# A change to a kernel

A Trainium2 kernel in raw Bass. Each change is traced through the code before it is run; then its result is given, and at the end why.

## The inputs

From the reference program:

~~~python
kernel_name = 'mk_gnn_preln_d4_gnn_r8_3bf275'
~~~

The reference program's inputs, by name, type and shape:

~~~text
x: float32 [6250, 64]
src: int32 [200000]
dst: int32 [200000]
edge_type_8: int32 [200000]
edge_weight: float32 [200000]
L0_gnn_w1: float32 [64, 64]
L0_gnn_b1: float32 [64]
L0_gnn_w2: float32 [64, 64]
L0_gnn_b2: float32 [64]
L1_gnn_W1: float32 [128, 64]
L1_gnn_b1: float32 [64]
L1_gnn_W2: float32 [64, 64]
L1_gnn_b2: float32 [64]
L2_gnn_W_self: float32 [64, 64]
L2_gnn_b_self: float32 [64]
L2_gnn_W_neigh: float32 [64, 64]
L2_gnn_b_neigh: float32 [64]
L3_gnn_basis1: float32 [4, 64, 64]
L3_gnn_comp1: float32 [8, 4]
L3_gnn_root1: float32 [64, 64]
L3_gnn_bias1: float32 [64]
L3_gnn_basis2: float32 [4, 64, 64]
L3_gnn_comp2: float32 [8, 4]
L3_gnn_root2: float32 [64, 64]
L3_gnn_bias2: float32 [64]
~~~

## The kernel

This version passes the check below. Parts that the changes do not touch are left out, as marked.

~~~python
import concourse.bass as bass
from concourse import mybir
from contextlib import ExitStack
N = 6250
E = 200000
D = 64
T = 8
NB = 4
P = 128
J = 50
NPAD = P * J
ST = 2
GH = 2
G = ST * GH
SH = P * GH
SC = ST * SH
K = 8
KD = 4
NI = -(-E // (SC * K))
NS = NI * K
EP = NS * SC
EH = EP // ST
NCH = NS * G
AW = D + T
JG = 10
NG = J // JG
# ... lines 27 to 31 left out
ROUND = 1.5 * 2.0 ** 23
# ... lines 33 to 37 left out
NGRP = -(-(NC + NPAD // WN) // P)
TP = NGRP * P
BS = P // WN
# ... lines 41 to 46 stand in the diff
               edge_w1, edge_b1, edge_w2, edge_b2,
               self_wT, self_b, neigh_wT, neigh_b,
               basis1, comp1, root1, bias1, basis2, comp2, root2, bias2, out):
    f32, f16, bf16, i32 = mybir.dt.float32, mybir.dt.float16, mybir.dt.bfloat16, mybir.dt.int32
    ALU = mybir.AluOpType
    ACT = mybir.ActivationFunctionType
    AX = mybir.AxisListType
    tab = nc.dram_tensor("node_table", [NPAD, D], f32).ap()
    ytab = nc.dram_tensor("typed_table", [NPAD * T, D], f32).ap()
    spread = nc.dram_tensor("spread_table", [EP + NPAD, AW], f32).ap()
    scans = nc.dram_tensor("scan_rows", [EP, D], f32).ap()
# ... lines 58 to 63 stand in the diff
            return ctx.enter_context(nc.sbuf_tensor(name, shape, dt))
        def sem(name):
            return ctx.enter_context(nc.semaphore(name))
        src_i = sb("src_i", [P, NCH + K * G], i32)
        srct_i = sb("srct_i", [P, NCH + K * G], i32)
        wgt_inv = sb("wgt_inv", [P, 2 * NCH])
        wgt_s, inv_s = wgt_inv[:, 0:NCH], wgt_inv[:, NCH:2 * NCH]
        keep0 = wgt_inv[:, 0:TP // 2].bitcast(bf16)
        hi_s = sb("hi_s", [P, NCH], f16)
        lo_s = sb("lo_s", [P, NCH], f16)
        xs = sb("xs", [P, J, D])
        hs = sb("hs", [P, J, D])
        ws = sb("ws", [P, J, D])
        big = sb("big", [P, 2 * J * D + J * AW])
# ... lines 78 to 91 left out
            return t[:, :, :].rearrange("p j d -> p (j d)")[:, n * w:n * w + w]
        dst_e, fa = part(es, 0), part(es, 1)
        fb, typ_e = part(rs, 0), part(rs, 1)
# ... lines 95 to 102 stand in the diff
        iota_r = sb("iota_r", [P, CW, HQ], f16)
        ones16 = sb("ones16", [P, 1], bf16)
# ... lines 105 to 107 left out
        pair = sb("pair", [P, ST])
# ... lines 109 to 118 left out
        idx = sb("idx", [P, K, G], i32)
        gat = sb("gat", [P, K, GH, ST, D])
        flags = sb("flags", [P, 2, KD, SH], bf16)
        keep = flags[:, 0, :, :]
        typb = flags[:, 1, :, :]
# ... lines 124 to 129 stand in the diff
        row_k = sb("row_superchunk", [P, J])
        cross = sb("cross", [P, J])
# ... lines 132 to 134 left out
        oh = sb("oh", [P, 2, HB // HQ, P, HQ], f16)
        ol = sb("ol", [P, 2, HB // HQ, CW, HQ], f16)
# ... lines 137 to 160 left out
        fil, fit, tpr, hsm, zed = (shared[:, a:a + c].rearrange("p (b n) -> p b n", b=2)
# ... lines 162 to 170 left out
        def bank(n, w=512):
            return ps[:, 512 * n:512 * n + w]
# ... lines 173 to 183 left out
        s_v = sem("vector_chain")
# ... lines 185 to 194 left out
        s_sel = sem("slot_rows_spread")
# ... lines 196 to 214 left out
        s_bbk = sem("block_scans_transposed_back")
        s_srw = sem("slot_rows_kept")
# ... lines 217 to 222 stand in the diff
        s_pre = sem("partition_prefix_summed")
        s_endi = sem("end_index_ready")
# ... lines 225 to 228 left out
        s_gat = [sem(f"rows_gathered{k}") for k in range(K)]
        s_scl = sem("rows_scaled")
        s_turn = sem("rows_transposed")
# ... lines 232 to 234 left out
        s_dump = [sem(f"scan_rows_dumped{h}") for h in range(KD // 2)]
        s_keep = [sem(f"keep_loaded{h}") for h in range(KD // 2)]
        s_axe = [sem(f"spread_rows_loaded{h}") for h in range(KD // 2)]
# ... lines 238 to 246 left out
        s_zed = sem("edge_mlp_rectified")
        s_wsum = sem("inverse_counts_summed")
        s_wev = sem("inverse_counts_kept")
# ... lines 250 to 266 left out
        MLP = 1
        PADDED = [s for s in range(NS - K, NS) if EH + s * SH >= E]
# ... lines 269 to 272 left out
        def nth(q):
            return q - 1
# ... lines 275 to 307 left out
        def since(eng, semaphore, value):
            if not isinstance(value, int) or value > 0:
                eng.wait_ge(semaphore, value)
        def steps(eng, count, per, body, lag=0, tail=0):
# ... lines 312 to 322 left out
        def eights(eng, body, lag=0, tail=0):
# ... lines 324 to 333 left out
            for n in range(lag):
                unit(NI, n, lambda m, n=n: m > n)
        def lagged(c, n, lag):
            return (c if n >= lag else c - 1), (n - lag) % K
        def flags_loaded(q, h, i):
            return 32 * (nth(q) * NI + (NI if q > MLP else 0) + i)
        def dense(eng, body, trail):
            def unit(g):
                body(g, lambda m: not isinstance(g, int) or g >= m, lambda m: not isinstance(g, int) or g + m < NGRP)
# ... lines 343 to 346 left out
            for g in range(NGRP - 2, NGRP):
                unit(g)
# ... lines 349 to 357 stand in the diff
        n_w = 2 * len(bd) + len(bias) + 2 + 6
        block = ctx.enter_context(nc.Block())
        @block.sync
        def _(sp):
            sp.dma_start(src_i[:, 0:NCH], src).then_inc(s_edge, 16)
            sp.dma_start(fst[:, :].bitcast(i32).unsqueeze(2),
# ... lines 364 to 377 left out
            sp.dma_start(keep0[0:AW, :], keep_d.rearrange("g u -> (g u)")[None, :].to_broadcast([AW, TP])).then_inc(s_kpl, 16)
            sp.wait_ge(s_zs, 1)
            for n, (w, b) in {"g1": (gcn_w1, gcn_b1), "g2": (gcn_w2, gcn_b2),
# ... lines 381 to 385 left out
                if b is not None:
                    sp.dma_start(bias[n][:, :], b[None, :].to_broadcast([P, D])).then_inc(s_w, 16)
            for h in range(ST):
                sp.dma_start(eb2[D * h:D * h + D, :], edge_b2[:, None]).then_inc(s_w, 16)
            for n, (ba, co) in enumerate(((basis1, comp1), (basis2, comp2))):
                for h in range(2):
                    sp.dma_start(bas[n][D * h:D * h + D, :, :], ba.rearrange("b i o -> i b o")).then_inc(s_w, 16)
                sp.dma_start(com[n][:, :, :], co[None, :, :].to_broadcast([P, T, NB])).then_inc(s_w, 16)
            for t in range(ST):
                for a in range(4):
                    n = 4 * t + a
# ... lines 397 to 402 stand in the diff
            sp.dma_start(ax, sums_d[0:NPAD, :].rearrange("(p j) d -> p j d", j=J)).then_inc(s_ax, 16)
            sp.dma_start(wgt_s, wgt).then_inc(s_wgt, 16)
            def table(q, rows):
                for g in range(NG):
                    c = slice(g * JG, g * JG + JG)
                    sp.wait_ge(s_tabrdy, (q - 1) * NG + g + 1)
                    sp.dma_start(tab.rearrange("(p j) d -> p j d", j=J)[:, c, :], rows[:, c, :]).then_inc(s_tab, 16)
            def typed_table(m):
                rows = ytab.rearrange("(p j t) d -> p j (t d)", j=J, t=T)
                for y in range(J // 5):
                    c = 5 * y + 5
                    sp.wait_ge(s_ya, m * J + c)
                    sp.dma_start(rows[:, 5 * y:c, :], ysl[:, y % 2, :, :]).then_inc(s_yd[y % 2], 16)
            def load_flags(s, h, n_rows, w):
                slots = keep8[:, KD * h:KD * h + KD, :] if n_rows == 1 else flags[:, :, 2 * h:2 * h + 2, :]
                for n in range(ST):
                    row = flags_d[0:n_rows, bass.ds(n * EH + s * SH, w * SH)][None, :, :].to_broadcast([D, n_rows, w * SH])
                    if n_rows == 1:
                        to = slots[D * n:D * n + D, :, :].rearrange("d k n -> d (k n)").unsqueeze(1)
                    else:
                        to = slots[D * n:D * n + D, :, :, :].rearrange("d r k n -> d r (k n)")
                    sp.dma_start(to, row).then_inc(s_keep[h], 16)
            def load_spread(s, h):
# ... lines 426 to 432 stand in the diff
                    if q == MLP:
                        load_flags(2 * h, h, 2, 2)
                        load_spread(2 * h, h)
                    else:
                        load_flags(KD * h, h, 1, KD)
                def within(s):
                    return not isinstance(s, int) or s < NS
                def step(s, c, n, live):
                    if q != MLP and n % KD == 0 and live(KD) and within(s + KD):
                        sp.wait_ge(s_scan, nth(q) * NS + s)
                        load_flags(s + KD, 1 - n // KD, 1, KD)
                    if q == MLP and n % 2 == 0 and within(s + KD):
                        sp.wait_ge(s_axc, s + 2)
                        load_spread(s + KD, n // 2 % 2)
# ... lines 447 to 452 stand in the diff
                sp.dma_start(mid[:, :], scans[MIDROW:MIDROW + 1, :].to_broadcast([P, D])).then_inc(s_mid, 16)
            table(1, ws)
            edge_pass(1)
            table(2, hs)
# ... lines 457 to 461 left out
            for g in range(NG):
                c = slice(g * JG, g * JG + JG)
                sp.wait_ge(s_fin, g + 1)
                sp.dma_start(out.rearrange("(p j) d -> p j d", j=J)[:, c, :], ws[0:N // J, c, :]).then_inc(s_out, 16)
            for h in range(KD // 2):
# ... lines 467 to 469 left out
        def _(pool):
            loose = {"allow_small_or_imprecise_dtypes": True}
# ... lines 472 to 477 stand in the diff
            nc.gpsimd.memset(ones16[:, :], 1.0)
            nc.gpsimd.memset(zeroes[:, :], 0.0)
            nc.gpsimd.memset(ones[:, :], 1.0).then_inc(s_iota, 1)
            nc.gpsimd.memset(ident[:, :], 0.0)
            nc.gpsimd.memset(lower[:, :], 0.0).then_inc(s_const, 1)
            pool.wait_ge(s_const, 1)
            nc.gpsimd.affine_select(out=ident[:, :], in_=ident[:, :], compare_op=ALU.not_equal, fill=1.0,
                                    base=0, pattern=[[-1, P]], channel_multiplier=1)
            nc.gpsimd.affine_select(out=lower[:, :], in_=lower[:, :], compare_op=ALU.is_ge, fill=1.0,
                                    base=0, pattern=[[-1, P]], channel_multiplier=1).then_inc(s_const, 1)
# ... lines 488 to 504 left out
            def sums(rows, result):
                w = D // 2
                while w:
                    to = ws[:, :, 0:w] if w > 1 else result.unsqueeze(2)
                    follow(nc.gpsimd.tensor_tensor(to, rows[:, :, 0:w], rows[:, :, w:2 * w], ALU.add))
                    rows, w = ws, w // 2
# ... lines 511 to 532 left out
            def gather_chunks(x):
                nc.gpsimd.indirect_dma_start(chk[:, :], None, ctab[:, :],
                                             bass.IndirectOffsetOnAxis(ap=chunk_i[:, x:x + 1], axis=0)).then_inc(s_chk, 16)
# ... lines 536 to 540 left out
            for b in range(2):
                pool.wait_ge(s_ctd[b], 16 * 2 * ST)
# ... lines 543 to 551 left out
            def edge_pass(q):
                table = tab if q < 3 else ytab
                if q < 3:
                    pool.wait_ge(s_tab, 16 * q * NG)
# ... lines 556 to 558 left out
                def step(s, c, k, live):
                    pool.wait_ge(s_idx, nth(q) * IDXF + s + 1)
                    since(pool, s_turn, nth(q) * NS + s - (K - 1))
                    pool.sem_inc(s_go_pool, 1)
# ... lines 563 to 568 stand in the diff
                eights(pool, step, tail=1)
                for h in range(KD // 2):
                    pool.wait_ge(s_dump[h], 32 * NI * q)
                if q == MLP:
                    pool.wait_ge(s_endi, 1)
                for j in range(J):
                    nc.gpsimd.indirect_dma_start(es[:, j, :], None, scans[:, :],
                                                 bass.IndirectOffsetOnAxis(ap=end_i[:, j:j + 1], axis=0)
                                                 ).then_inc(s_ends[j // JG], 16)
            pool.wait_ge(s_zero, 16 * zero_parts)
            for j in range(J):
                if j % JG == 0:
                    pool.wait_ge(s_sprd, j // JG + 1)
                nc.gpsimd.indirect_dma_start(spread[:, :], bass.IndirectOffsetOnAxis(ap=start_i[:, j:j + 1], axis=0),
# ... lines 583 to 586 left out
        def _(act):
# ... lines 588 to 599 left out
            def keep_transposed(name, g):
# ... lines 601 to 603 left out
                nc.scalar.copy(tsl[:, c % 2, :], wide(c % 2)).then_inc(s_lc, 1)
            def typed(m, g, some=range(JG)):
                for j in range(g * JG + some[0], g * JG + some[-1] + 1):
# ... lines 607 to 609 left out
                    nc.scalar.copy(ysl[:, y % 2, j % 5, :], bank(4 + j % 2)).then_inc(s_ya, 1)
            def group(g):
                return slice(g * JG, g * JG + JG)
            def edge_pass(q):
                lag = 3 if q == MLP else 1
                def step(s, c, n, live):
                    b, k = n % 2, n % KD
                    if q == MLP and live(0):
                        act.wait_ge(s_axe[k // 2], 16 * (c * 2 + n // KD + 1))
                        since(act, s_turn, nth(q) * NS + s - 1)
                        for to, first in ((axf, 0), (axl, T)):
                            last = nc.scalar.copy(to[:, b, :, :, :].rearrange("p g t d -> p t g d"),
                                                  axe[:, k, :, :, first:first + D])
                        last.then_inc(s_axc, 1)
                    if q == MLP and live(1):
                        act.wait_ge(s_hsum, s)
# ... lines 626 to 636 stand in the diff
                        act.wait_ge(s_back, nth(q) * NS + s - lag + 1)
                        since(act, s_dump[k1 // 2], 16 * (nth(q) * NI * 2 + c1 * 2 + n1 // KD))
                        nc.scalar.copy(dmp[:, k1, :, :, :],
                                       bank(2 + k1 % 2, G * D).rearrange("p (g t d) -> p t g d", g=GH, t=ST)
                                       ).then_inc(s_evac, 1)
                        if k1 % 2:
                            act.wait_ge(s_evac, nth(q) * NS + s - lag + 1)
                            act.dma_start(scans[bass.ds((s - lag - 1) * SC, 2 * SC), :].rearrange("(p r) d -> p (r d)", p=P),
# ... lines 645 to 648 left out
            for n in range(4 * ST):
                for g in range(GH):
                    m = GH * n + g
                    act.wait_ge(s_ctt, m + 1)
                    since(act, s_ctd[n % 2], 16 * (n // 2))
# ... lines 654 to 659 stand in the diff
                act.wait_ge(s_kt, g + 1)
                if live:
                    act.wait_ge(s_soh, 8 * g + 4 * h - 4)
                nc.scalar.copy(keys[:, :, h * BS:h * BS + BS],
                               bank(6, 3 * P).rearrange("p (f u) -> p f u", f=3)[:, :, h * BS:h * BS + BS]).then_inc(s_key, 1)
            def keep_slot_rows(b, h, live):
                act.wait_ge(s_bbk, b + 1)
                if live is not None:
                    act.wait_ge(s_slot[h], 16 * live)
                nc.scalar.copy(srw[:, h, :], bank(7, AW)).then_inc(s_srw, 1)
# ... lines 670 to 693 left out
            for t in range(NG + 2):
# ... lines 695 to 700 left out
                if t < NG:
                    act.wait_ge(s_le, PLAIN.index(("g1", t)) + 1)
                    nc.scalar.activation(hs[:, group(t), :], hs[:, group(t), :], ACT.Gelu).then_inc(s_go, 1)
# ... lines 704 to 733 left out
        def _(dve):
            v = nc.vector
            chained, roots = [0], [0]
            def link(ins):
                chained[0] += 1
                ins.then_inc(s_v, 1)
                dve.wait_ge(s_v, chained[0])
# ... lines 741 to 748 left out
            def rows(a, n=J):
# ... lines 750 to 771 left out
            def end_rows(q, g):
                c = group(g)
                dve.wait_ge(s_mid, 16 * q)
                link(v.tensor_tensor(share[:, :, :], rows(mid, JG), cols(cross[:, c], JG), ALU.mult))
                dve.wait_ge(s_ends[g], 16 * JG * q)
                link(v.tensor_tensor(es[:, c, :], es[:, c, :], share[:, :, :], ALU.max if q == MLP else ALU.add))
            def split(f, q, r):
                link(v.tensor_scalar(q, f, 1.0 / J, -(J - 1) / (2.0 * J), ALU.mult, ALU.add))
                link(v.tensor_scalar(q, q, ROUND, None, ALU.add))
                link(v.tensor_scalar(q, q, ROUND, None, ALU.subtract))
                link(v.scalar_tensor_tensor(out=r, in0=q, scalar=-float(J), in1=f, op0=ALU.mult, op1=ALU.add))
            dve.wait_ge(s_edge, 16)
            link(v.tensor_copy(fa, src_i[:, 0:NCH]))
# ... lines 785 to 790 stand in the diff
            dve.wait_ge(s_iota, 1)
            def onehots(to, ids, vals):
                n, w = vals.shape[0], ids.shape[1]
                return v.tensor_tensor(to, ids.unsqueeze(1).to_broadcast([n, HB // HQ, w, HQ]),
                                       vals.rearrange("p (q i) -> p q i", i=HQ).unsqueeze(2).to_broadcast([n, HB // HQ, w, HQ]),
                                       ALU.is_equal)
            def step_onehots(ahead):
                b = ahead
                link(v.tensor_scalar(fst_k[:, :], fst[:, :], -float(ahead), None, ALU.add))
                link(v.tensor_scalar(fst_g[:, 0:CK], fst_k[:, :], 1.0 / P, -(P - 1) / (2.0 * P), ALU.mult, ALU.add))
                link(v.tensor_scalar(fst_g[:, 0:CK], fst_g[:, 0:CK], ROUND, None, ALU.add))
                link(v.tensor_scalar(fst_g[:, 0:CK], fst_g[:, 0:CK], ROUND, None, ALU.subtract))
                link(v.scalar_tensor_tensor(out=fst_u[:, 0:CK], in0=fst_g[:, 0:CK], scalar=-float(P), in1=fst_k[:, :],
# ... lines 804 to 841 left out
            dve.wait_ge(s_sel, 1)
# ... lines 843 to 861 left out
            dve.wait_ge(s_ctt, GH * 4 * ST)
# ... lines 863 to 868 left out
            def fill_index(q):
                v.tensor_copy(idx[:, :, :].rearrange("p k g -> p (k g)"), idx_tab[q][:, 0:K * G]).then_inc(s_idx, K)
# ... lines 871 to 877 left out
            def typed_weights():
                for n in range(2):
# ... lines 880 to 883 left out
                    for h in range(2):
                        half = slice(D * h, D * h + D)
                        last = v.tensor_reduce(out=wz[n][half, h, :].rearrange("p (t o) -> p t o", t=T),
                                               in_=wprod[half, :, :, :].rearrange("p t b o -> p t o b"),
                                               axis=AX.X, op=ALU.add)
                    link(last)
            def mask_sources(g):
                dve.wait_ge(s_chk, 16 * (g + 1))
                since(dve, s_kt, g)
                v.scalar_tensor_tensor(out=klm[:, :], in0=chk[:, 0:CH], scalar=sc_w[:, bass.ds(g, 1)], in1=chk[:, CH:2 * CH],
                                       op0=ALU.is_equal, op1=ALU.mult).then_inc(s_klm, 1)
# ... lines 895 to 914 left out
            def group_of_steps(g, live, more):
                for n in range(8):
# ... lines 917 to 928 left out
                    if n % 4 == 2 and live(1):
                        scan_block(2 * g + h - 2, h, is_at(g, 1) and h == 0, live(2))
                    if n % 4 == 3 and (live(1) or h):
                        sum_terms(2 * g + h - 1, 1 - h, live(2) or live(1) and h)
            def last_blocks():
                scan_block(2 * NGRP - 2, 0, False, True)
# ... lines 935 to 942 stand in the diff
                    v.tensor_copy(fil[:, 1, SH - 1:SH], bank(6, 1))
                    link(v.tensor_copy(fit[:, 1, SH - 1:SH], ps[:, 512 * 6 + 1:512 * 6 + 2]))
                def step(s, c, n, live):
                    b = n % 2
# ... lines 947 to 952 stand in the diff
                                            scale[:, bass.ds(s * G, G)].unsqueeze(2).to_broadcast([P, G, D]),
                                            ALU.mult).then_inc(s_scl, 1)
                    if q == MLP and live(0):
                        dve.wait_ge(s_turn, nth(q) * NS + s + 1)
                        dve.wait_ge(s_keep[n // 2 % 2], flags_loaded(q, n // 2 % 2, c * 2 + n // KD + 1))
                        since(dve, s_fil, s)
                        v.tensor_tensor_scan(fil[:, b, :], keep[:, n % KD, :], bank(4 + b, SH),
                                             fil[:, 1 - b, SH - 1:SH], ALU.mult, ALU.add)
                        v.tensor_tensor_scan(fit[:, b, :], keep[:, n % KD, :], bank(4 + b)[:, SH:2 * SH],
                                             fit[:, 1 - b, SH - 1:SH], ALU.mult, ALU.add).then_inc(s_fil, 1)
                        dve.wait_ge(s_fil, s + 1)
                        since(dve, s_mlp, s - 1)
                        v.tensor_tensor(hsm[:, b, :], bank(b, SH), fil[:, b, :], ALU.add).then_inc(s_hsum, 1)
                        since(dve, s_wsum, s - 1)
                        v.scalar_tensor_tensor(out=tpr[:, b, :], in0=typb[:, n % KD, :], scalar=typc[:, 0:1],
                                               in1=fit[:, b, :], op0=ALU.is_equal, op1=ALU.mult
                                               ).then_inc(s_tpr, 1)
                    if live(1):
                        c1, n1 = lagged(c, n, 1)
                        if q == MLP:
                            dve.wait_ge(s_zed, s)
                            values, kept, op = zed[:, 1 - b, :], keep[:, n1 % KD, :], ALU.max
                        else:
                            dve.wait_ge(s_turn, nth(q) * NS + s)
                            dve.wait_ge(s_keep[n1 // KD], flags_loaded(q, n1 // KD, c1 + 1))
                            values, kept, op = bank(1 - b, SH), keep8[:, n1, :], ALU.add
                        since(dve, s_scan, nth(q) * NS + s - 1)
# ... lines 980 to 985 stand in the diff
            link(v.tensor_reduce(out=deg[:, :], in_=cnt[:, :, :], axis=AX.X, op=ALU.add))
            v.tensor_tensor_scan(csum[:, :], ones[:, :], deg[:, :], 0.0, ALU.mult, ALU.add).then_inc(s_tot, 1)
# ... lines 988 to 991 left out
            def whole(result, scale, step):
                link(v.tensor_scalar(result, result, scale, -(step - 1) / (2.0 * step), ALU.mult, ALU.add))
                link(v.tensor_scalar(result, result, ROUND, None, ALU.add))
                link(v.tensor_scalar(result, result, ROUND, None, ALU.subtract))
            def row_of(result, e):
                link(v.tensor_scalar(row_h[:, :], e, float(EH), None, ALU.is_ge))
                link(v.scalar_tensor_tensor(out=row_u[:, :], in0=row_h[:, :], scalar=-float(EH), in1=e,
# ... lines 999 to 1034 left out
            for t in range(NG + 2):
                if t < NG:
                    c = group(t)
                    v.tensor_tensor(ws[:, c, :], ax[:, c, 0:D], cols(gcnf[:, c], JG), ALU.mult).then_inc(s_lin, 1)
# ... lines 1039 to 1079 left out
            for t in range(NG + 1):
                if t > 0:
                    norm(group(t - 1)).then_inc(s_lin, 1)
                if t < NG:
                    c = group(t)
                    end_rows(2, t)
                    v.tensor_tensor(ws[:, c, :], es[:, c, :], cols(meanf[:, c], JG), ALU.mult).then_inc(s_lin, 1)
# ... lines 1087 to 1094 left out
            for t in range(NG):
# ... lines 1096 to 1099 left out
                v.tensor_scalar(hs[:, c, :], es[:, c, :], 0.0, None, ALU.max).then_inc(s_lin, 1)
# ... lines 1101 to 1106 left out
            for t in range(NG):
# ... lines 1108 to 1110 left out
                v.tensor_tensor(ws[:, c, :], es[:, c, :], xs[:, c, :], ALU.add).then_inc(s_fin, 1)
        @block.tensor
        def _(pe):
            pe.wait_ge(s_const, 2)
            for ahead in range(2):
                pe.wait_ge(s_foh, ahead + 1)
# ... lines 1117 to 1124 left out
            nc.tensor.transpose(bank(2)[0:NGRP, 2 * P:3 * P], mk[:, :], ident[:, :]).then_inc(s_stp, 1)
            pe.wait_ge(s_val, 1)
            for h in range(2):
                for n in range(WN):
                    last = nc.tensor.matmul(bank(3)[n * BS:n * BS + BS, h * NGRP:h * NGRP + NGRP],
                                            ident[:, h * BS:h * BS + BS], sc_t[:, :], start=True, stop=True)
            last.then_inc(s_sel, 1)
            def count_sources(s, i, k, live):
                b = k % 2
                pe.wait_ge(s_oh, s + 1)
                for c in range(HB):
                    last = nc.tensor.matmul(bank(0, J), oh[:, b, c // HQ, :, c % HQ], ol[:, b, c // HQ, 0:J, c % HQ],
                                            start=is_at(s, 0) and c == 0,
# ... lines 1138 to 1143 stand in the diff
                for g in range(GH):
                    m = GH * n + g
                    since(pe, s_cte, m - 3)
                    for f, rows in enumerate((f_win, f_src, f_col, f_typ)):
                        last = nc.tensor.transpose(bank(4 + m % 4)[0:NS // 4, f * P:f * P + P],
                                                   rows.rearrange("p (s g t) -> p g t s", g=GH, t=ST)
                                                   [:, g, t, a * (NS // 4):(a + 1) * (NS // 4)], ident[:, :])
                    last.then_inc(s_ctt, 1)
            def turn_keys(g, live):
# ... lines 1153 to 1155 left out
                for f, rows in enumerate((klm[:, :], chk[:, 2 * CH:3 * CH], chk[:, 3 * CH:4 * CH])):
# ... lines 1157 to 1168 left out
            def turn_sums(b, h):
                pe.wait_ge(s_sum, b + 1)
                nc.tensor.transpose(bank(4 + h)[0:AW, 2 * P:3 * P], slr[:, h, :], ident[:, :]).then_inc(s_fwd, 1)
            def turn_scans(b, h, live):
# ... lines 1173 to 1175 left out
                nc.tensor.transpose(bank(7, AW), slt[:, h, :],
                                    ident[0:AW, 0:AW]).then_inc(s_bbk, 1)
# ... lines 1178 to 1234 left out
            def typed(m, g):
                c = ORDER_T.index((f"y{m}", g))
                pe.wait_ge(s_lc, c + 1)
                for j in range(g * JG, g * JG + JG):
                    since(pe, s_ya, m * J + j - 1)
# ... lines 1240 to 1245 left out
            def edge_pass(q):
                mlp = q == MLP
                lag = 2 if mlp else 1
# ... lines 1249 to 1254 stand in the diff
                        if wgt_tab[q] is not None:
# ... lines 1256 to 1261 stand in the diff
                            since(pe, s_scan, nth(q) * NS + s - 1)
                        pe.sem_inc(s_go_pe, 1)
                        for g in range(GH):
                            last = nc.tensor.transpose(by_edge(bank(b, SH), g),
                                                       gat[:, k, g, :, :].rearrange("p t d -> p (t d)"), ident[:, :])
                        if mlp:
                            pe.wait_ge(s_axc, s + 1)
                            since(pe, s_tpr, s - 1)
                            pe.sem_inc(s_go_pe, 1)
                            for to, rows in ((bank(4 + b, SH), axf), (bank(4 + b)[:, SH:2 * SH], axl)):
                                for g in range(GH):
                                    last = nc.tensor.transpose(by_edge(to, g), rows[:, b, g, :, :].rearrange("p t d -> p (t d)"),
                                                               ident[:, :])
# ... lines 1275 to 1288 stand in the diff
                        b1 = (k - lag) % 2
                        pe.wait_ge(s_scan, nth(q) * NS + s - lag + 1)
                        since(pe, s_evac, nth(q) * NS + s - lag - 1)
                        pe.sem_inc(s_go_pe, 1)
                        for g in range(GH):
# ... lines 1294 to 1299 stand in the diff
            for t in range(NG + 2):
                if t < NG:
                    turn("g1", t, ws)
                if 0 <= t - 1 < NG:
                    turn("g2", t - 1, hs)
                if t < NG:
                    multiply("g1", t)
                if 0 <= t - 2 < NG:
                    turn("ab", t - 2, hs)
# ... lines 1309 to 1355 left out
    before = _np.concatenate([_np.full(1, -1, dst.dtype), dst[:-1]])
# ... lines 1357 to 1377 left out
~~~

## The check

Each version is built for the chip and then run in the instruction-level simulator with its race detector on. The run must end, and the outputs must be finite and agree with the reference within bounds. A version can fail by a data race, a semaphore race, a deadlock, NaN or inf, wrong values, a read of memory that it has not written, or a refusal by the build. The simulator fills memory that was never written with NaN and refuses most reads of bytes that still belong to an earlier tile. The race detector takes semaphore waits and drains, with what follows from them, as order. Queue order serves between TensorE's matmuls and transposes, except in the row-tile case below; on another engine it does not order a compute instruction's write after an earlier compute instruction's read, whatever the distance. It also counts as data races, when nothing orders them, two engines on one PSUM bank and 32-partition quadrant, reads included; two matmuls from different row tiles of one tiling mode into one bank and quadrant; and two Pool instructions in which different Q7 cores both read or both write the same 16 partitions, the cores being counted from each operand's start partition. A wait on an engine's compute instruction covers its earlier compute instructions. Most reads of SBUF or PSUM bytes last written under another tensor's name are refused, padding included.

## Change 1, to the kernel above

~~~diff
--- before.py
+++ after.py
@@ -41,6 +41,9 @@
 NF = 4
 CW = (J + T) * WN
 SLOTS = TP * WN
+JB = 5
+JA = J // JB
+BY_PRODUCT = {1: (1, 4, 6), 2: (0, 1, 2, 4, 5, 6), 3: (), 4: ()}
 MIDROW = (EH - SH * 2) * ST + (P - 1) * 2 * G + G + GH - 1
 def gnn_kernel(nc, x, src, dst, typ, wgt, dst_row, prev_row, typ_row,
                gcn_w1, gcn_b1, gcn_w2, gcn_b2,
@@ -58,6 +61,7 @@
     flags_d = nc.dram_tensor("keep_and_type_rows", [2, EP], bf16).ap()
     ctab = nc.dram_tensor("chunk_table", [NC, NF * CH], f32).ap()
     keep_d = nc.dram_tensor("step_keeps", [NGRP, P], bf16).ap()
+    group_d = nc.dram_tensor("node_group_rows", [NS, P], f16).ap()
     sums_d = nc.dram_tensor("slot_sums", [NPAD + SLOTS, AW], f32).ap()
     with ExitStack() as ctx:
         def sb(name, shape, dt=f32):
@@ -95,8 +99,16 @@
         row_d, row_p = part(ax, 0), part(ax, 1)
         f_win, f_src, f_col, f_typ, f_par = part(es, 0), part(rs, 0), part(ax, 0), part(rs, 1), part(ax, 1)
         x3w = J * 3 * D // 2
+        x3p = big[:, 0:x3w].bitcast(bf16).rearrange("p (n j d) -> p n j d", n=3, d=D)
+        masks = big[:, x3w:x3w + JA * P].bitcast(bf16).rearrange("p (b a e) -> p b a e", b=2, a=JA)
         x3 = big[:, 0:x3w].bitcast(bf16).rearrange("p (j n) -> p j n", j=J)
         aw = (J + T) * P // 2
+        grp = sb("node_groups", [P, NS])
+        nodes = sb("nodes_in_groups", [P, NS])
+        grp_id = sb("group_ids", [P, JA, P], f16)
+        node_id = sb("node_ids", [P, JB])
+        grows = sb("group_rows", [P, K, P], f16)
+        picked = sb("picked_nodes", [P, JB, D])
         ident = sb("ident", [P, P])
         lower = sb("lower", [P, P])
         iota_hi = sb("iota_hi", [P, P, HQ], f16)
@@ -124,6 +136,7 @@
         keep8 = flags[:, :, :, :].rearrange("p r k n -> p (r k) n")
         dmp = sb("dmp", [P, KD, ST, GH, D])
         scn = sb("scn", [P, 2, SH])
+        group_t = scn[:, :, :].rearrange("p b n -> p (b n)")[0:NS // 4, 0:2 * P].bitcast(f16)
         row_h = sb("row_half", [P, J])
         row_u = sb("row_edge", [P, J])
         row_q = sb("row_pair", [P, J])
@@ -217,6 +230,15 @@
         s_slot = [sem(f"slot_rows_scattered{h}") for h in range(2)]
         s_ax = sem("node_sums_loaded")
         s_wgt = sem("edge_weights_loaded")
+        s_grp = sem("node_groups_split")
+        s_grt = sem("node_groups_transposed_to_rows")
+        s_grk = sem("node_group_rows_kept")
+        s_grd = sem("node_group_rows_written")
+        s_grl = [sem(f"node_group_rows_loaded{h}") for h in range(2)]
+        s_x3p = sem("table_rows_split")
+        s_msk = sem("node_groups_masked")
+        s_pgt = sem("rows_multiplied")
+        s_sel = sem("rows_picked")
         s_tabrdy = sem("table_values_ready")
         s_tab = sem("table_written")
         s_tot = sem("partition_totals_ready")
@@ -349,9 +371,20 @@
             trail()
         def is_at(s, unit):
             return isinstance(s, int) and s == unit
+        def by_dma(q, n):
+            return G - (n in BY_PRODUCT[q]), (GH - (n in BY_PRODUCT[q])) * (NS - K + n in PADDED)
         def gathered(q, s, c, n):
-            left_out = GH if NS - K + n in PADDED else 0
-            return 16 * (G * (nth(q) * NI + c + 1) - left_out * (nth(q) + is_at(s, NS - K + n)))
+            done = sum(NI * by_dma(o, n)[0] - by_dma(o, n)[1] for o in range(1, q))
+            per, left_out = by_dma(q, n)
+            return 16 * (done + (c + 1) * per - left_out * is_at(s, NS - K + n))
+        def products_until(q, c, n):
+            done = NI * sum(len(BY_PRODUCT[o]) for o in range(1, q))
+            return done + c * len(BY_PRODUCT[q]) + sum(m < n for m in BY_PRODUCT[q])
+        def place(s, c, n, ahead):
+            c1, n1 = c + (n + ahead) // K, (n + ahead) % K
+            return s + ahead, c1, n1, not isinstance(s, int) or s + ahead < NS
+        def product_loads(q):
+            return NI * sum(len(BY_PRODUCT[o]) > 0 for o in range(1, q))
         zero_rows = EP + NPAD
         zero_per = zrow // AW * P
         zero_parts = -(-zero_rows // zero_per)
@@ -397,6 +430,8 @@
                     sp.wait_ge(s_cte, 2 * n + 2)
                     rows = ctab[(t * NS + a * (NS // 4)) * 2:(t * NS + (a + 1) * (NS // 4)) * 2, :]
                     sp.dma_start(rows.rearrange("(s u) n -> s (u n)", u=2), cst[0:NS // 4, n % 2, :]).then_inc(s_ctd[n % 2], 16)
+            sp.wait_ge(s_grk, 1)
+            sp.dma_start(group_d.rearrange("(a s) p -> s a p", a=4), group_t.rearrange("s (a p) -> s a p", a=4)).then_inc(s_grd, 16)
             sp.wait_ge(s_rowd, 32)
             for h in range(2):
                 sp.wait_ge(s_slot[h], 16 * NGRP)
@@ -426,7 +461,15 @@
                 sp.dma_start(axe[:, 2 * h:2 * h + 2, :, :, :].rearrange("p k t g d -> p (k t g d)"),
                              spread[bass.ds(s * SC, 2 * SC), :].rearrange("(p r) d -> p (r d)", p=P)
                              ).then_inc(s_axe[h], 16)
+            def load_groups(c, h):
+                rows = group_d[bass.ds(c * K + h * KD, KD), :].rearrange("k e -> (k e)")[None, :].to_broadcast([P, KD * P])
+                sp.dma_start(grows[:, KD * h:KD * h + KD, :].rearrange("p k e -> p (k e)"), rows).then_inc(s_grl[h], 16)
             def edge_pass(q):
+                if BY_PRODUCT[q]:
+                    sp.wait_ge(s_grd, 16)
+                    since(sp, s_msk, products_until(q, 0, 0))
+                    for h in range(2):
+                        load_groups(0, h)
                 if q == MLP:
                     sp.wait_ge(s_scat, 16 * J)
                 for h in range(2):
@@ -447,6 +490,9 @@
                     if q == MLP and n % 2 and within(s - 1 + KD):
                         sp.wait_ge(s_scan, nth(q) * NS + s + 1)
                         load_flags(s - 1 + KD, n // 2 % 2, 2, 2)
+                    if BY_PRODUCT[q] and n % KD == KD - 1 and (not isinstance(c, int) or c + 1 < NI):
+                        since(sp, s_msk, products_until(q, c, n + 1))
+                        load_groups(c + 1, n // KD)
                 eights(sp, step, 0, 1)
                 for h in range(2):
                     sp.wait_ge(s_dump[h], 32 * NI * q)
@@ -472,6 +518,8 @@
             nc.gpsimd.iota(iota_hi[:, :, :], [[1, P], [0, HQ]], base=1, channel_multiplier=0, **loose)
             nc.gpsimd.iota(iota_r[:, 0:J * WN, :], [[1, J * WN], [0, HQ]], base=0, channel_multiplier=0, **loose)
             nc.gpsimd.iota(iota_r[:, J * WN:CW, :], [[1, T * WN], [0, HQ]], base=0, channel_multiplier=0, **loose)
+            nc.gpsimd.iota(grp_id[:, :, :], [[1, JA], [0, P]], base=0, channel_multiplier=JA, **loose)
+            nc.gpsimd.iota(node_id[:, :], [[1, JB]], base=0, channel_multiplier=0, **loose)
             nc.gpsimd.iota(chunk_n[:, :], [[1, CK]], base=0, channel_multiplier=CK, **loose)
             nc.gpsimd.iota(step_n[:, :], [[P, NGRP]], base=0, channel_multiplier=1, **loose)
             nc.gpsimd.memset(share[:, :, :], 1.0)
@@ -563,6 +611,8 @@
                     for g in range(G):
                         if any(is_at(s, unit) for unit in PADDED) and g % ST == ST - 1:
                             continue
+                        if k in BY_PRODUCT[q] and g == G - 1:
+                            continue
                         nc.gpsimd.indirect_dma_start(gat[:, k, g // ST, g % ST, :], None, table[:, :],
                                                      bass.IndirectOffsetOnAxis(ap=idx[:, k, g:g + 1], axis=0)
                                                      ).then_inc(s_gat[k], 16)
@@ -626,11 +676,11 @@
                         nc.scalar.activation(hsm[:, 1 - b, :], hsm[:, 1 - b, :], ACT.Relu).then_inc(s_relu, 1)
                     if q == MLP and live(2):
                         act.wait_ge(s_mlp, s - 1)
+                        act.wait_ge(s_wsum, s - 1)
                         since(act, s_scan, nth(q) * NS + s - 3)
                         nc.scalar.activation(zed[:, b, :], bank(6, SH), ACT.Relu,
                                              bias=eb2[:, 0:1]).then_inc(s_zed, 1)
-                        act.wait_ge(s_wsum, s - 1)
-                        nc.scalar.copy(inv_s[:, bass.ds((s - 2) * G, G)], bank(7, G)).then_inc(s_wev, 1)
+                        nc.scalar.copy(inv_s[:, bass.ds((s - 2) * G, G)], bank(6)[:, SH:SH + G]).then_inc(s_wev, 1)
                     if live(lag):
                         c1, n1 = lagged(c, n, lag)
                         k1 = n1 % KD
@@ -654,6 +704,8 @@
                     nc.scalar.copy(cst[0:NS // 4, n % 2, :].rearrange("s (u f g e) -> s u f g e", u=2, f=NF, g=GH)[:, :, :, g, :],
                                    bank(4 + m % 4)[0:NS // 4, :].rearrange("s (f u e) -> s u f e", u=2, f=NF)
                                    ).then_inc(s_cte, 1)
+            act.wait_ge(s_grt, 1)
+            nc.scalar.copy(group_t, bank(1)[0:NS // 4, :]).then_inc(s_grk, 1)
             root()
             act.wait_ge(s_rowd, 32)
             def keep_keys(g, h, live):
@@ -785,6 +837,12 @@
             split(fa, fb, lo_s[:, :])
             link(v.tensor_scalar(f_src, fb, 1.0, None, ALU.add))
             link(v.tensor_copy(hi_s[:, :], f_src))
+            last_chunks = fa.rearrange("p (s g) -> p s g", g=G)[:, :, G - 1]
+            link(v.tensor_scalar(grp[:, :], last_chunks, 1.0 / JB, -(JB - 1) / (2.0 * JB), ALU.mult, ALU.add))
+            link(v.tensor_scalar(grp[:, :], grp[:, :], ROUND, None, ALU.add))
+            link(v.tensor_scalar(grp[:, :], grp[:, :], ROUND, None, ALU.subtract))
+            v.scalar_tensor_tensor(out=nodes[:, :], in0=grp[:, :], scalar=-float(JB), in1=last_chunks,
+                                   op0=ALU.mult, op1=ALU.add).then_inc(s_grp, 1)
             dve.wait_ge(s_row, 80)
             v.scalar_tensor_tensor(out=srct_i[:, 0:NCH], in0=fa, scalar=float(T), in1=typ_e.bitcast(i32),
                                    op0=ALU.mult, op1=ALU.add).then_inc(s_split, 1)
@@ -935,8 +993,43 @@
                 sum_terms(2 * NGRP - 1, 1, True)
                 scan_block(2 * NGRP - 1, 1, False, True)
             dense(dve, group_of_steps, last_blocks)
+            def split_table(q):
+                rows = ws if q == MLP else hs
+                since(dve, s_tab, 16 * NG * min(q, 2))
+                for n in range(3):
+                    last = v.tensor_copy(x3p[:, n, :, :], rows[:, :, :])
+                    if n < 2:
+                        link(last)
+                        link(v.tensor_tensor(hs[:, :, :], rows[:, :, :], x3p[:, n, :, :], ALU.subtract))
+                        rows = hs
+                last.then_inc(s_x3p, 1)
+            def mask_groups(q, s, c, n):
+                if n not in BY_PRODUCT[q]:
+                    return
+                h = n // KD
+                dve.wait_ge(s_grl[h], 16 * (product_loads(q) + c + 1))
+                dve.wait_ge(s_pgt, products_until(q, c, n - 1)) if n > 0 else since(dve, s_pgt, products_until(q, c, 0) - (K - 1 in BY_PRODUCT[q]))
+                v.tensor_tensor(masks[:, n % 2, :, :], grows[:, n, :].unsqueeze(1).to_broadcast([P, JA, P]),
+                                grp_id[:, :, :], ALU.is_equal).then_inc(s_msk, 1)
+            def pick_nodes(q, s, c, n):
+                if n not in BY_PRODUCT[q]:
+                    return
+                dve.wait_ge(s_pgt, products_until(q, c, n + 1))
+                since(dve, s_turn, nth(q) * NS + s - (K - 1))
+                link(v.scalar_tensor_tensor(out=picked[:, :, :], in0=node_id[:, :].unsqueeze(2).to_broadcast([P, JB, D]),
+                                            scalar=nodes[:, bass.ds(s, 1)],
+                                            in1=bank(7, JB * D).rearrange("p (b d) -> p b d", b=JB),
+                                            op0=ALU.is_equal, op1=ALU.mult))
+                v.tensor_reduce(out=gat[:, n, GH - 1, ST - 1, :], in_=picked[:, :, :].rearrange("p b d -> p d b"), axis=AX.X,
+                                op=ALU.add).then_inc(s_sel, 1)
             def edge_pass(q):
                 scale = wgt_tab[q]
+                if BY_PRODUCT[q]:
+                    split_table(q)
+                    for s in range(3):
+                        mask_groups(q, s, 0, s)
+                        if s == 0:
+                            pick_nodes(q, 0, 0, 0)
                 link(v.memset(scn[:, 1, SH - 1:SH], 0.0))
                 if q == MLP:
                     dve.wait_ge(s_crs, 1)
@@ -947,6 +1040,8 @@
                     if live(0):
                         dve.wait_ge(s_gat[n], gathered(q, s, c, n))
                         v.tensor_copy(idx[:, n, :], idx_tab[q][:, bass.ds((s + K) * G, G)]).then_inc(s_idx, 1)
+                        if n in BY_PRODUCT[q] and scale is not None:
+                            dve.wait_ge(s_sel, products_until(q, c, n + 1))
                         if scale is not None:
                             rows4 = gat[:, n, :, :, :].rearrange("p g t d -> p (g t) d")
                             v.tensor_tensor(rows4, rows4,
@@ -980,6 +1075,11 @@
                         since(dve, s_back, nth(q) * NS + s - 2)
                         v.tensor_tensor_scan(scn[:, 1 - b, :], kept, values,
                                              scn[:, b, SH - 1:SH], ALU.mult, op).then_inc(s_scan, 1)
+                    if live(0):
+                        for ahead, work in ((1, pick_nodes), (3, mask_groups)):
+                            s1, c1, n1, there = place(s, c, n, ahead)
+                            if there:
+                                work(q, s1, c1, n1)
                 eights(dve, step, 1, tail=1)
             dve.wait_ge(s_ax, 16)
             link(v.tensor_copy(cnt[:, :, :], ax[:, :, D:AW]))
@@ -1138,6 +1238,11 @@
                                             stop=is_at(s, NHB - 1) and c == HB - 1)
                 last.then_inc(s_hist, 1)
             steps(pe, NHB // 2, 2, count_sources, tail=1)
+            pe.wait_ge(s_grp, 1)
+            for a in range(4):
+                last = nc.tensor.transpose(bank(1)[0:NS // 4, a * P:a * P + P], grp[:, a * (NS // 4):(a + 1) * (NS // 4)],
+                                           ident[:, :])
+            last.then_inc(s_grt, 1)
             pe.wait_ge(s_fld, 1)
             for n in range(4 * ST):
                 t, a = n // 4, n % 4
@@ -1249,6 +1354,21 @@
                 scaled = sum(w is not None for w in wgt_tab[:q])
                 def by_edge(a, g):
                     return a.rearrange("d (p g) -> d g p", g=GH)[:, g, :]
+                def multiply_rows(s, c, n):
+                    if n not in BY_PRODUCT[q]:
+                        return
+                    pe.wait_ge(s_msk, products_until(q, c, n + 1))
+                    since(pe, s_sel, products_until(q, c, n))
+                    for a in range(JA):
+                        for t in range(3):
+                            last = nc.tensor.matmul(bank(7, JB * D), masks[:, n % 2, a, :],
+                                                    x3p[:, t, JB * a:JB * a + JB, :].rearrange("p j d -> p (j d)"),
+                                                    start=a == 0 and t == 0, stop=a == JA - 1 and t == 2)
+                    last.then_inc(s_pgt, 1)
+                if BY_PRODUCT[q]:
+                    pe.wait_ge(s_x3p, sum(len(BY_PRODUCT[o]) > 0 for o in range(1, q + 1)))
+                    for s in range(2):
+                        multiply_rows(s, 0, s)
                 def step(s, c, k, live):
                     b = k % 2
                     if live(0):
@@ -1256,6 +1376,8 @@
                             pe.wait_ge(s_scl, scaled * NS + s + 1)
                         else:
                             pe.wait_ge(s_gat[k], gathered(q, s, c, k))
+                            if k in BY_PRODUCT[q]:
+                                pe.wait_ge(s_sel, products_until(q, c, k + 1))
                         if mlp:
                             since(pe, s_hsum, s - 1)
                         else:
@@ -1275,14 +1397,13 @@
                         last.then_inc(s_turn, 1)
                     if mlp and live(1):
                         pe.wait_ge(s_relu, s)
-                        since(pe, s_zed, s - 1)
+                        since(pe, s_wev, s - 1)
                         pe.sem_inc(s_go_pe, 1)
                         nc.tensor.matmul(bank(6, SH), bd["w2"][:, :], hsm[:, 1 - b, :],
                                          start=True, stop=True).then_inc(s_mlp, 1)
                         pe.wait_ge(s_tpr, s)
-                        since(pe, s_wev, s - 1)
                         for g in range(GH):
-                            last = nc.tensor.matmul(bank(7)[:, ST * g:ST * g + ST], by_edge(tpr[:, 1 - b, :], g),
+                            last = nc.tensor.matmul(bank(6)[:, SH + ST * g:SH + ST * g + ST], by_edge(tpr[:, 1 - b, :], g),
                                                     pair[:, :], start=True, stop=True)
                         last.then_inc(s_wsum, 1)
                     if live(lag):
@@ -1294,6 +1415,10 @@
                             last = nc.tensor.transpose(bank(2 + b1)[:, g * P:g * P + P],
                                                        by_edge(scn[:, b1, :], g), ident[:, :])
                         last.then_inc(s_back, 1)
+                    if live(0):
+                        s1, c1, n1, there = place(s, c, k, 2)
+                        if there:
+                            multiply_rows(s1, c1, n1)
                 eights(pe, step, lag, tail=1)
             pe.wait_ge(s_tot, 1)
             nc.tensor.matmul(bank(6, 1), lower[:, :], csum[:, J - 1:J], start=True, stop=True).then_inc(s_pre, 1)
~~~

### Trace

1. The diff, hunk by hunk.
   - Constants: JB=5, JA=10 and BY_PRODUCT, listing steps 1,4,6 in pass 1 and 0,1,2,4,5,6 in pass 2.
   - DRAM `group_d`. Views `x3p` and `masks` in `big`, `group_t` in `scn`. Tensors grp, nodes, grp_id, node_id, grows, picked.
   - Nine semaphore assignments, with `s_sel = sem("rows_picked")` last.
   - Counting helpers by_dma, gathered, products_until, place, product_loads.
   - SP: writes `group_d` and loads `grows`. Pool: two iotas and one gather omitted per product step. ACT: inverse counts now come from bank 6 columns SH..SH+3, plus a copy of bank 1 to `group_t`.
   - DVE: group split, split_table, mask_groups, pick_nodes, new waits on s_sel. PE: transposes into bank 1, multiply_rows into bank 7, the weight sums moved to bank 6.

2. Sizes. SC=512, SC*K=4096, NI=49, NS=392, SH=256. `x3w` is 50*3*64/2 = 4800 words, and `masks` spans JA*P = 1280 words = 2560 bf16 = 2*10*128, which fits its shape. `big` has 6400+3600 = 10000 words, and 6080 are used. New SBUF per partition is about 1568+1568+2560+20+2048+1280 bytes, roughly 9 KiB; the total cannot be formed from the printed lines.

3. Does the gather count match the omitted gathers? PADDED needs 100352+256s >= 200000, so s = 390 and 391, giving n = 6 and 7. For n=6 in pass 1, per is 3. In the last trip g=1 and g=3 are skipped, so 2 are issued; by_dma gives left_out (2-1)*1 = 1 and 3-1 = 2. For n=7, per is 4, left_out is 2, and 2 are issued. The counts agree.

4. Bank 6 shared by MLP output and weight sums: PE writes columns 0..255, then 256..259. ACT now waits for `s_wsum` before reading either. PE's next write does `since(pe, s_wev, s - 1)`, and s_wev follows the zed activation on ACT, so a wait on it covers both reads. With start=True each write overwrites and nothing accumulates across the two column sets. The Trainium skill's PSUM page says first_mm clears only bits, so the 256 finished columns keep their data. That closes.

5. The multiply itself: bank(7, 320) is 1280 bytes, one bank. Thirty matmuls run with start only at a=0,t=0. Both operands are bf16. DVE writes `picked` with one PSUM tensor input. Legal.

6. Each new semaphore name against existing names. The setup already has `s_sel = sem("slot_rows_spread")`. The new line `s_sel = sem("rows_picked")` comes later in the same function, before the engine blocks are defined, so the Python name now refers to one semaphore everywhere. The setup code in PE, `last.then_inc(s_sel, 1)` after the bank(3) matmuls, and in DVE, `dve.wait_ge(s_sel, 1)`, both use it. The setup pair still works, but leaves the value at 1 before the first pick. Nothing printed clears it.

7. The effect on counts. pick_nodes increments by 1, and the waits use products_until with no offset. After m picks the value is m+1, so a wait for m passes after m-1 picks. Can this deadlock? No, the value is only too high. Can different increments race for a threshold? PE's setup increment is waited on by DVE before DVE's first pick, so the increments have one order. The issue is therefore an unprotected access, not the order of increments.

8. Bank 7 in pass 1: products 1, 4, 6. multiply_rows for 6 at PE step 4 asks s_sel >= 2, which holds once pick 1 is done. Is pick 4's read of bank 7 still ordered? PE also waits s_msk >= 3, whose mask is issued at the end of DVE step 3, after pick_nodes for 4 in the same loop. A wait on it covers the earlier pick. Pass 1's bank 7 closes by that line, not by s_sel.

9. Bank 7 in pass 2. products_until(2,0,0) = 49*3 = 147. Multiply 1 in the preamble waits on mask 1, which DVE issues after pick 0: covered. Multiply 2 is at the end of PE step 0. It waits s_msk >= 150; mask 2 is issued in the DVE preamble, before step 0. It also waits s_sel >= products_until(2,0,2) = 149. The value after pick 0 is 1+147+1 = 149, so it passes. Pick 1, which reads bank 7 through `in1=bank(7, JB * D)`, is issued at the end of DVE step 0, after idx and any scaling. PE's step 0 waits reach s_scl or s_gat, and at most DVE work before that pick. Nothing orders pick 1's read before multiply 2's write. That is an unordered DVE read and PE write of one bank, and the product may be overwritten as well. It recurs wherever products are adjacent.

10. `gat` in pass 1. Where a pass has no scale, PE waits `pe.wait_ge(s_sel, products_until(q, c, k + 1))`. For step 1 of trip 0 that is s_sel >= 1, already met by setup. Pick 1 writes gat[:,1,1,1,:] at the end of DVE step 0, with s_sel reaching 2 afterwards. PE's step 1 has only s_gat[1] and skipped waits (`since` with 0), so the transpose of gat[:,1] is not ordered behind tensor_reduce. Whether wgt_tab[1] is None is on a left-out line; if it is scaled, s_scl from DVE covers the read. Step 9 does not depend on this.

11. DVE's own wait on s_sel before scaling: the scaler reads what tensor_reduce wrote on the same engine. The VectorE page of the Trainium skill says DRAIN does not make a same-engine read after write safe, so a semaphore wait is needed. In pass 2, if scaled, s_sel >= products_until(2,0,1)=148 holds before pick 0 completes, again one short.

12. Remaining places. `group_t` in scn is written by ACT after s_grt, and SP stores it after s_grk. The later scn memset has no printed wait on s_grd by DVE, yet DVE's mask wait on s_grl follows SP's wait on s_grd, and masks precede the memset. It closes. The reuse of `big` rests on left-out lines.

13. Weighing: the name collision leaves every pick wait one increment short. Bank 7 in pass 2 is unordered on every schedule by the printed waits, and the gathered slot in pass 1 is probably met earlier. NaN from that slot is possible only if the timing falls badly, while a race detector should object regardless. The forecast is a data race.

Verdict before the run: it fails with a data race (chance of passing: 4 in 100).

### Result

The version failed with a data race.

~~~text
RaceCondition: Single-core race (core 0)
WRITE(gat) without proper synchronization with prior op READ(gat) which is PE instruction #11425, but this WRITE is only synchronized with PE instructions through #11423.
Prior Instruction I-10599 :  PE Matmult out=[dt.float32@ps_set+513:[[4096, 128], [2, 128]]] in=[dt.float32@ident_set:[[128, 128], [1, 128]], dt.float32@gat_set+384:[[2048, 128], [1, 128]]] start_tensor_calc=True stop_tensor_calc=True is_transpose=True tile_size=(128, 128) tile_position=(0, 0) 
Current Instruction I-6033 : DVE TensorReduce wait:S[vector_chain]>=148 out=[dt.float32@gat_set+448:[[2048, 128], [1, 64]]] in=[dt.float32@picked_nodes_set:[[320, 128], [1, 64], [64, 5]]] op=AluOpType.add axis=AxisListType.X  update:S[rows_picked]++1
~~~

## Trying a fix

Step 10 found it: gat_set+448 is pick 1's `gat[:, 1, 1, 1, :]`, and PE #11425 is step 1's transpose at +384, let through by the setup's increment of `s_sel`. The picks need their own semaphore. `link` inside the likely looped `pick_nodes` has the same excess: its constant wait counts once.

~~~diff
--- before.py
+++ after.py
@@ -239,5 +239,6 @@
         s_msk = sem("node_groups_masked")
         s_pgt = sem("rows_multiplied")
-        s_sel = sem("rows_picked")
+        s_pick = sem("rows_picked")
+        s_pmul = sem("candidate_rows_masked")
         s_tabrdy = sem("table_values_ready")
         s_tab = sem("table_written")
@@ -1017,10 +1018,11 @@
                 dve.wait_ge(s_pgt, products_until(q, c, n + 1))
                 since(dve, s_turn, nth(q) * NS + s - (K - 1))
-                link(v.scalar_tensor_tensor(out=picked[:, :, :], in0=node_id[:, :].unsqueeze(2).to_broadcast([P, JB, D]),
-                                            scalar=nodes[:, bass.ds(s, 1)],
-                                            in1=bank(7, JB * D).rearrange("p (b d) -> p b d", b=JB),
-                                            op0=ALU.is_equal, op1=ALU.mult))
+                v.scalar_tensor_tensor(out=picked[:, :, :], in0=node_id[:, :].unsqueeze(2).to_broadcast([P, JB, D]),
+                                       scalar=nodes[:, bass.ds(s, 1)],
+                                       in1=bank(7, JB * D).rearrange("p (b d) -> p b d", b=JB),
+                                       op0=ALU.is_equal, op1=ALU.mult).then_inc(s_pmul, 1)
+                dve.wait_ge(s_pmul, products_until(q, c, n + 1))
                 v.tensor_reduce(out=gat[:, n, GH - 1, ST - 1, :], in_=picked[:, :, :].rearrange("p b d -> p d b"), axis=AX.X,
-                                op=ALU.add).then_inc(s_sel, 1)
+                                op=ALU.add).then_inc(s_pick, 1)
             def edge_pass(q):
                 scale = wgt_tab[q]
@@ -1042,5 +1044,5 @@
                         v.tensor_copy(idx[:, n, :], idx_tab[q][:, bass.ds((s + K) * G, G)]).then_inc(s_idx, 1)
                         if n in BY_PRODUCT[q] and scale is not None:
-                            dve.wait_ge(s_sel, products_until(q, c, n + 1))
+                            dve.wait_ge(s_pick, products_until(q, c, n + 1))
                         if scale is not None:
                             rows4 = gat[:, n, :, :, :].rearrange("p g t d -> p (g t) d")
@@ -1359,5 +1361,5 @@
                         return
                     pe.wait_ge(s_msk, products_until(q, c, n + 1))
-                    since(pe, s_sel, products_until(q, c, n))
+                    since(pe, s_pick, products_until(q, c, n))
                     for a in range(JA):
                         for t in range(3):
@@ -1378,5 +1380,5 @@
                             pe.wait_ge(s_gat[k], gathered(q, s, c, k))
                             if k in BY_PRODUCT[q]:
-                                pe.wait_ge(s_sel, products_until(q, c, k + 1))
+                                pe.wait_ge(s_pick, products_until(q, c, k + 1))
                         if mlp:
                             since(pe, s_hsum, s - 1)
~~~

With `s_pick` starting at 0, each transpose waits for its own pick, and each product waits until the pick before it has read bank 7. `s_pmul` follows the trip, so every reduce waits for its own multiply. Pick s+1 needs only a product issued at PE step s-1, so no cycle appears. The left-out reuse of `big` and `hs` and the room for one more semaphore remain risks; passing is more likely than not. Chance of passing: 77 in 100.

The patched version passed the check.

The run confirms that the two changes together pass; neither was tried alone, so the `link` fault is not proven, and the loop rests on left-out lines. The patched version was not run on a chip. This is a cure: no pick, product or overlap of the change is taken back. "needs only a product issued at PE step s-1" is false: the pick also waits `since(dve, s_turn, ...)`, and step 1's product comes before PE step 0.

## Why change 1 failed

Where each increment is by 1, as here, a wait for at least a count protects only if each increment outside the count is ordered after the wait or after the increments that the wait counts. Python binds a name to its last assignment, so the setup's one increment, which comes before every pick, entered the count of the picks. Before the change Pool gathered all four rows of slot 1, and the wait on `s_gat[k]` covered the transposes.

The same rule makes `link` likely too weak in `pick_nodes`: it waits for a constant of a Python counter, which later trips of a runtime loop would already meet, and queue order does not make a Vector read after a Vector write safe.

A chip could be harmed too (not run): the engines synchronise only through semaphores, as the Trainium skill's overview states, and an early transpose can take a row not yet picked.

The trace in hindsight. The forecast was right. Steps 6, 7 and 10 decide the case, and they hold. Step 10 left the scale of pass 1 open; the result shows the read unprotected, so that pass is likely unscaled. Step 13 ranked bank 7 of pass 2 as certain but expected the `gat` slot earlier, as happened. The bank 7 pair of step 9 and the scaling of step 11 were not reached; the patched version counts `s_pick` from zero and has neither. Step 2's total and step 12's reuse of `big` rested on left-out lines. The trace missed the constant wait of `link` inside the body that is likely repeated at run time.

To carry over. When a change adds a semaphore to a long kernel, search for its Python name in the existing setup; a second binding merges two counters, and waits that leave out the other use's increments can then pass early by that many.
